# A change to a kernel

A Trainium2 kernel in raw Bass. Each change is traced through the code before it is run; then its result is given, and at the end why.

## The inputs

The reference program's inputs, by name, type and shape:

~~~text
x: float32 [32, 128, 128]
ctx_1024: float32 [32, 128, 128]
mask_BxS2_if1: int32 [32, 128]
L0_attn_W_in: float32 [128, 512]
L0_attn_conv_w: float32 [256, 1, 4]
L0_attn_conv_b: float32 [256]
L0_attn_W_x: float32 [256, 96]
L0_attn_W_dt: float32 [64, 256]
L0_attn_b_dt: float32 [256]
L0_attn_W_out: float32 [256, 128]
L0_attn_A_log: float32 [256, 16]
L0_attn_D: float32 [256]
L0_xattn_Wq: float32 [128, 128]
L0_xattn_Wk: float32 [128, 128]
L0_xattn_Wv: float32 [128, 128]
L0_xattn_Wo: float32 [128, 128]
L0_xattn_bo: float32 [128]
L0_ffn_gate_w: float32 [8, 128]
L0_ffn_w1: float32 [8, 512, 128]
L0_ffn_w2: float32 [8, 128, 512]
L0_ffn_w3: float32 [8, 512, 128]
~~~

## The kernel

This version passes the check below. Parts that the changes do not touch are left out, as marked.

~~~python
import concourse.bass as bass
from concourse import mybir
from contextlib import ExitStack
F32 = mybir.dt.float32
BF16 = mybir.dt.bfloat16
I32 = mybir.dt.int32
U32 = mybir.dt.uint32
ALU = mybir.AluOpType
ACT = mybir.ActivationFunctionType
AX = mybir.AxisListType
P = 128
B, L, D = 32, 128, 128
S = 4
G = B // S
T = S * L
DIN, NST, DTR, KCONV = 256, 16, 64, 4
H, HD = 16, 8
AHEAD = 3
E, F = 8, 512
FC = F // P
STRIDE = B * L + P
NT = (2 * B * L + E * (P - 1)) // P + 1
NT += -NT % 8
ROW = D + 2
EPS = 1e-5
NEG = -1e30
RESET = 1e25
ROUTER_LINKS, GAPS, CHOSEN = 24, 7, 11
def build(nc, a, out):
    ctx = ExitStack()
    with ctx:
        def sb(name, shape, dt=F32):
            return ctx.enter_context(nc.sbuf_tensor(name, shape, dt))
        def sem(name):
            return ctx.enter_context(nc.semaphore(name))
        ident = sb("ident", [P, P])
        identb = sb("identb", [P, P], BF16)
        w_in = sb("w_in", [P, 2 * DIN])
        w_conv = sb("w_conv", [P, KCONV, DIN])
        conv_b = sb("conv_b", [P, 2])
        w_dtl = sb("w_dtl", [P, 2, DTR])
        w_bc = sb("w_bc", [P, 2, 3, 2 * NST])
        w_dt = sb("w_dt", [DTR, DIN])
        b_dt = sb("b_dt", [P, 2])
        w_out = sb("w_out", [P, 2, D])
        a_log = sb("a_log", [P, 2, NST])
        a_neg = sb("a_neg", [P, 2, NST])
        d_col = sb("d_col", [P, 2])
        d_diag = sb("d_diag", [P, 2, P])
        sel32 = sb("sel32", [96, 2 * NST])
# ... lines 51 to 86 left out
        bu = scan[:, 0]
        hst = scan[:, 1]
        hc = sb("hc", [P, 3, 2, T])
        yg = zabs
        sx = sb("sx", [P, S, D])
        stats = sb("stats", [P, S, 6])
        mv = sb("mv", [P, S, 2])
        lnv = sb("lnv", [P, S])
        rstd = sb("rstd", [P, S])
        x1 = sb("x1", [P, S, D])
        x1b = sb("x1b", [P, S, D])
        cn = sb("cn", [P, S, D])
        cT = sb("cT", [P, T])
        rot = sb("rot", [P, 4, T])
        bc_rest = rot[0:96, 0, :]
        conv_taps = rot[:, 0:2, :].rearrange("p a t -> p (a t)").rearrange("p (k c) -> p k c", k=KCONV)
        qk = sb("qk", [P, 2, T])
        k_heads = scan[:, 0, 0:2].rearrange("p a b t -> p (a b) t")
        ao_own = scan[:, 1, 0].rearrange("p b (j q) -> p b j q", j=4)
        v = sb("v", [P, S, D])
        pad = sb("pad", [P, T])
        mbias = sb("mbias", [P, S, L], BF16)
        smax = sb("smax", [P, 2, H])
        nmax = sb("nmax", [P, 2, H])
        den = sb("den", [P, 2, H])
        prob = sb("prob", [P, 2, 4, 4, L])
        w2 = prob[:, :, :, :, :].rearrange("p a j c m -> p (a j) c m")
        pT = sb("pT", [P, 2, 4, L])
        rden = sb("rden", [P, 2, H])
        aoT = sb("aoT", [P, T])
        x1T = aoT
        x2 = sb("x2", [P, S, ROW])
        x2_all = sb("x2_all", [P, B, D])
        x2T = cT
        lg = sb("lg", [P, S, E])
        m8 = sb("m8", [P, S, 8])
        i8 = sb("i8", [P, S, 8], U32)
        idxf = sb("idxf", [P, S, 2])
        oh = sb("oh", [P, S, 2, E])
        ohb = sb("ohb", [P, S, E], BF16)
        lab = sb("lab", [P, S, E])
        fac = sb("fac", [P, S, 2, E])
        gap = sb("gap", [P, S, 2, E])
# ... lines 130 to 163 left out
        place = sb("place", [P, 8])
        dest = sb("dest", [P, 8], I32)
        yk = [x[:, :, :].rearrange("p k (s d) -> p (k s) d", s=S) for x in (du, u, sres, zabs)]
        acc = (sx, pT[:, 0])
        fstats = pT[:, 1, 0, 0:2 * S * 6].rearrange("p (b s k) -> p b s k", b=2, k=6)
        fmv = pT[:, 1, 1, 0:2 * S * 2].rearrange("p (b s k) -> p b s k", b=2, k=2)
        frstd = pT[:, 1, 2, 0:2 * S].rearrange("p (b s) -> p b s", b=2)
        fin = (x1, x1b)
        bank = [ctx.enter_context(nc.psum_tensor(f"bank{i}", [P, 512], F32)) for i in (0, 1)]
        quad = ctx.enter_context(nc.psum_tensor("quad", [P, 4, 512], F32))
        bank += [quad[:, i] for i in range(4)]
        pair = ctx.enter_context(nc.psum_tensor("pair", [P, 2, 512], F32))
        bank += [pair[:, i] for i in range(2)]
        bank = [b if i > 1 else b[:, :] for i, b in enumerate(bank)]
        y_ps = quad[:, 2:4]
        xg = nc.dram_tensor("xg", (E * STRIDE + P, ROW), F32, kind="Internal").ap()
        y2 = nc.dram_tensor("y2", (2 * B * L + (NT + 1) * P, D), F32, kind="Internal").ap()
        y2r = y2[0:2 * B * L, :].rearrange("(g s t k) d -> g t s (k d)", s=S, t=L, k=2)
        names = """passed w_load w_later w13_load pool_const dve_const act_const
        x_load ctx_load mask_load w2_load xT_ps xT_sb conv_ps res_ps u_sb sres_sb bc_ps dtl_ps bc_hi bc_res1 bc_mid_s bc3_sb dtl_sb
        z_ps zabs_sb zexp_sb softp delta_sb du_sb delta_set
        b_ps b_sb bu_sb a_ps h_sb c_ps hc_sb y_sum yg_sb o_ps
        ln_sum ln_stat ln_var ln_log ln_rstd x1_sb x1b_sb ln_part x1T_ps x1T_sb cT_ps cT_sb proj_ps v_ps v_sb rot_sb qk_sb k_heads_sb
        pad_sb mask_sb s_ps s_max s_neg p_sb rden_sb pn_sb pT_ps pT_sb pT3_sb pv_ps ao_own_sb aoT_sb wo_ps
        x2_sb x2T_ps x2T_sb lg_ps route gexp_sb rank_ps pos_sb scat x2_sent
        tail tail_store table_sb table_link
        xs_load0 xs_load1 xs_load2 xs_load3 xsT_ps xsT_sb up_ps silu_sb gate_sb gT_ps gT_sb y_ps_s y_sb place_sb dest_sb y_out0 y_out1 y_out2 y_out3
        yk_load0 yk_load1 yk_load2 yk_load3 acc_s f_sum f_stat f_var f_log f_rstd fin_sb fin_rest fin_store0 fin_store1""".split()
        s = {n: sem(n) for n in names}
        xr = a["x"].rearrange("(g s) t d -> g t s d", s=S)
        cr = a["ctx_1024"].rearrange("(g s) t d -> g t s d", s=S)
        mr = a["mask"].rearrange("(g t) -> g t", t=T)
        outr = out.rearrange("(g s) t d -> g t s d", s=S)
        block = ctx.enter_context(nc.Block())
        W_LOADS, W_LATER = [], []
        def load(dst, src):
            W_LOADS.append((dst, src))
        def load_later(dst, src):
            W_LATER.append((dst, src))
        load(w_in[:, :], a["W_in"])
        load(conv_taps, a["conv_w"].partition_broadcast(P))
        load(conv_b[:, :], a["conv_b"])
        load(w_dtl[:, :, :], a["W_x"][:, :, 0:DTR])
# ... lines 207 to 218 left out
        NW, NL = len(W_LOADS), len(W_LATER)
        def early(eng, which):
            for n in which.split():
                eng.sem_inc(s[n], 16 if n in ("fin_store0", "fin_store1") else 1)
        def plain(eng):
            eng.sem_inc(s["passed"], 1)
        @block.sync
        def _(sp):
# ... lines 227 to 232 left out
            def group_in(g, dst, src, count):
                sp.dma_start(dst[:, :, :], src[bass.ds(g, 1)].rearrange("g t s d -> (g t) s d")).then_inc(s[count], 16)
            def mask_in(g):
                sp.dma_start(mask_b[:, :], mr[bass.ds(g, 1)].rearrange("a t -> (a t)").partition_broadcast(P)).then_inc(s["mask_load"], 16)
# ... lines 237 to 240 left out
            with sp.Fori(0, G - 1) as g:
                sp.wait_ge(s["cT_ps"], g + 1)
                plain(sp)
                group_in(g + 1, cn, cr, "ctx_load")
                sp.wait_ge(s["ln_sum"], 1 + g * 2 + 1)
                plain(sp)
                group_in(g + 1, xn, xr, "x_load")
                sp.wait_ge(s["pad_sb"], 1 + g + 1)
                plain(sp)
                mask_in(g + 1)
            sp.wait_ge(s["pv_ps"], G * 4 * S)
# ... lines 252 to 260 left out
            def rows_in(j, b):
                r = sp.value_load(table[0:1, 1, bass.ds(j, 1)], min_val=0, max_val=E * STRIDE)
                sp.dma_start(xs[:, b, :], xg[bass.ds(r, P), :]).then_inc(s[f"xs_load{b}"], 16)
# ... lines 264 to 269 left out
            with sp.Fori(0, NT // 4) as it:
                for b in range(4):
                    j = it * 4 + b
                    sp.wait_ge(s["xsT_ps"], 1 + j + 4)
                    plain(sp)
                    sp.wait_ge(s["dest_sb"], j + 4)
                    plain(sp)
                    rows_in(j + 7, (b + 3) % 4)
            def results_in(g, b):
                sp.dma_start(yk[b].rearrange("p (s k) d -> p s (k d)", k=2), y2r[bass.ds(g, 1)].rearrange("g t s d -> (g t) s d")).then_inc(s[f"yk_load{b}"], 16)
            def store(g, b):
                for n in ("fin_sb", "fin_rest"):
                    sp.wait_ge(s[n], (g + 1) * (S // 2))
                    if not isinstance(g, int):
                        plain(sp)
                sp.dma_start(outr[bass.ds(g, 1)].rearrange("g t s d -> (g t) s d"), fin[b][:, :, :]).then_inc(s[f"fin_store{b}"], 16)
            for b in range(4):
# ... lines 287 to 298 left out
        def _(pool):
            g_ = nc.gpsimd
            early(pool, "pad_sb delta_sb bu_sb x2_sent")
            cs = [0]
            def link(ins):
                cs[0] += 1
                ins.then_inc(s["pool_const"], 1)
                pool.wait_ge(s["pool_const"], cs[0])
            link(g_.memset(ident[:, :], 0.0))
            link(g_.affine_select(out=ident[:, :], in_=ident[:, :], compare_op=ALU.not_equal, fill=1.0, base=0,
                                  pattern=[[-1, P]], channel_multiplier=1))
            link(g_.memset(causal[:, :], 0.0))
            link(g_.affine_select(out=causal[:, :], in_=causal[:, :], compare_op=ALU.is_ge, fill=NEG, base=0,
                                  pattern=[[-1, L]], channel_multiplier=1))
            link(g_.memset(ones_b[:, :], 1.0))
            link(g_.affine_select(out=tri[:, :], in_=ones_b[:, :], compare_op=ALU.is_gt, fill=0.0, base=0,
                                  pattern=[[1, P]], channel_multiplier=-1))
            link(g_.memset(zrow[:, :], 0.0))
            link(g_.iota(zrow[:, D:D + 1], pattern=[[1, 1]], base=2 * B * L, channel_multiplier=1, allow_small_or_imprecise_dtypes=True))
            link(g_.memset(zrow[:, D + 1:D + 2], -1.0))
            link(g_.memset(xT[:, :, :], 0.0))
            link(g_.memset(eps_col[:, :], EPS))
            link(g_.memset(one_col[:, :], 1.0))
            link(g_.memset(ones8[:, :], 1.0))
            link(g_.iota(iota8[:, :], pattern=[[1, E]], base=0, channel_multiplier=0, allow_small_or_imprecise_dtypes=True))
            link(g_.iota(base[:, :], pattern=[[STRIDE, E]], base=0, channel_multiplier=0, allow_small_or_imprecise_dtypes=True))
            link(g_.iota(erow[:, :], pattern=[[STRIDE, E]], base=0, channel_multiplier=0, allow_small_or_imprecise_dtypes=True))
            link(g_.iota(tok2[:, :], pattern=[[2 * L, S]], base=0, channel_multiplier=2, allow_small_or_imprecise_dtypes=True))
            link(g_.iota(k128[:, :], pattern=[[P, B]], base=0, channel_multiplier=0, allow_small_or_imprecise_dtypes=True))
            link(g_.iota(jrow[:, :], pattern=[[1, NT + 8]], base=0, channel_multiplier=0, allow_small_or_imprecise_dtypes=True))
            def work(g):
                pool.wait_ge(s["softp"], g + 1)
                pool.wait_ge(s["a_ps"], 1 + g * 2 * NST)
                g_.tensor_tensor(delta[:, :, :], zpos[:, :, :], zabs[:, :, :], ALU.add).then_inc(s["delta_sb"], 1)
                pool.wait_ge(s["delta_sb"], 1 + g + 1)
                g_.tensor_tensor(du[:, :, :], delta[:, :, :], u[:, :, :], ALU.mult).then_inc(s["du_sb"], 1)
                pool.wait_ge(s["du_sb"], g + 1)
                plain(pool)
                for h in range(2):
                    last = g_.memset(delta[:, h, :].rearrange("p (s t) -> p s t", s=S)[:, :, 0:1], RESET)
                    last.then_inc(s["delta_set"], 1)
                for n in range(NST):
                    pool.wait_ge(s["b_sb"], 1 + g * NST + n + 1)
                    pool.wait_ge(s["h_sb"], 1 + g * 2 * NST + max(0, 2 * n - 4))
                    g_.tensor_tensor(bu[:, n % 3], du[:, :, :], b_row[:, n % AHEAD, :].unsqueeze(1).broadcast_to((P, 2, T)),
                                     ALU.mult).then_inc(s["bu_sb"], 1)
                pool.wait_ge(s["mask_load"], g * 16 + 16)
                plain(pool)
                g_.tensor_scalar(pad[:, :], mask_b[:, :], 0.0, NEG, ALU.is_equal, ALU.mult).then_inc(s["pad_sb"], 1)
                pool.wait_ge(s["pad_sb"], 1 + g + 1)
                pool.wait_ge(s["s_ps"], 1 + g * 8)
                g_.tensor_tensor(mbias[:, :, :], pad[:, :].rearrange("p (s t) -> p s t", s=S),
                                 causal[:, :].unsqueeze(1).broadcast_to((P, S, L)), ALU.add).then_inc(s["mask_sb"], 1)
                for i in (1, 0):
                    pool.wait_ge(s["rot_sb"], g * 4 + 4 - 2 * i)
                    g_.tensor_tensor(qk[:, i, :], rot[:, 2 * i, :], rot[:, 2 * i + 1, :], ALU.add).then_inc(s["qk_sb"], 1)
                pool.wait_ge(s["x1_sb"], g * S + S)
                pool.wait_ge(s["ln_sum"], 1 + g * 2)
                g_.tensor_tensor(x1b[:, :, :], x1[:, :, :], bo_b[:, :].unsqueeze(1).broadcast_to((P, S, D)), ALU.add).then_inc(s["x1b_sb"], 1)
            def scatter(g):
                pool.wait_ge(s["pos_sb"], 1 + g + 1)
                plain(pool)
                for t in range(S):
                    for k in range(2):
                        pool.indirect_dma_start(xg[:, :], bass.IndirectOffsetOnAxis(ap=pos[:, t, k:k + 1], axis=0),
                                                x2[:, t, :], None).then_inc(s["scat"], 16)
                pool.wait_ge(s["scat"], (g + 1) * 2 * S * 16)
                pool.sem_inc(s["x2_sent"], 1)
# ... lines 367 to 372 left out
            with pool.Fori(0, NT // 8) as it:
                for b in range(8):
                    pool.wait_ge(s["y_sb"], 1 + it * 8 + b + 1)
                    plain(pool)
                    pool.indirect_dma_start(y2[:, :], bass.IndirectOffsetOnAxis(ap=dest[:, b:b + 1], axis=0),
                                            ys[:, b % 4, :], None).then_inc(s[f"y_out{b % 4}"], 16)
            with pool.Fori(0, G // 2) as it:
                for b in range(2):
                    pool.wait_ge(s["f_rstd"], 2 * it + b + 1)
                    plain(pool)
                    pool.wait_ge(s[f"fin_store{b}"], 16 + it * 16)
                    plain(pool)
                    for t in range(S // 2, S):
                        g_.tensor_scalar(fin[b][:, t, :], acc[b][:, t, :], fmv[:, b, t, 0:1], frstd[:, b, t:t + 1],
                                         ALU.subtract, ALU.mult).then_inc(s["fin_rest"], 1)
        @block.scalar
        def _(act):
            A = nc.scalar.activation
            early(act, "a_ps b_sb")
            for dst, src in W_LOADS[1::2]:
                act.dma_start(dst, src).then_inc(s["w_load"], 16)
# ... lines 394 to 397 left out
            def x_in(m):
                act.wait_ge(s["xT_ps"], m + 1)
                A(xT[:, :, KCONV - 1:], bank[7].rearrange("p (s t) -> p s t", s=S), ACT.Copy).then_inc(s["xT_sb"], 1)
            def silus(m):
                nc.scalar.preload_act_table_set("silu_and_others")
                for h in range(2):
                    act.wait_ge(s["conv_ps"], m * 2 + h + 1)
                    A(u[:, h, :], bank[h], ACT.Silu, bias=conv_b[:, h:h + 1]).then_inc(s["u_sb"], 1)
                for h in range(2):
                    act.wait_ge(s["res_ps"], m * 2 + h + 1)
                    A(sres[:, h, :], bank[6 + h], ACT.Silu).then_inc(s["sres_sb"], 1)
                nc.scalar.preload_act_table_set("natural_log_exp_and_others")
            def bc_hi(m):
                act.wait_ge(s["bc_ps"], m + 1)
                A(bc3[:, :], bank[0][0:96, :], ACT.Copy).then_inc(s["bc_hi"], 1)
                act.wait_ge(s["dtl_ps"], m + 1)
                A(dtl[:, :], bank[1][0:DTR, :], ACT.Copy).then_inc(s["dtl_sb"], 1)
            def bc_middle(m):
                act.wait_ge(s["bc_res1"], m + 1)
                A(bc_mid[:, :], bc_rest[:, :], ACT.Copy).then_inc(s["bc_mid_s"], 1)
            def step_parts(m, h):
                act.wait_ge(s["delta_sb"], 1 + m)
                act.wait_ge(s["z_ps"], m * 2 + h + 1)
                A(zabs[:, h, :], bank[1], ACT.Abs, bias=b_dt[:, h:h + 1]).then_inc(s["zabs_sb"], 1)
                A(zpos[:, h, :], bank[1], ACT.Relu, bias=b_dt[:, h:h + 1]).then_inc(s["zabs_sb"], 1)
            def step_exp(m):
                act.wait_ge(s["zabs_sb"], m * 4 + 4)
                A(zabs[:, :, :], zabs[:, :, :], ACT.Exp, scale=-1.0).then_inc(s["zexp_sb"], 1)
            def step_log(m):
                act.wait_ge(s["zexp_sb"], m + 1)
                A(zabs[:, :, :], zabs[:, :, :], ACT.Ln, bias=one_col[:, :]).then_inc(s["softp"], 1)
            def b_out(m, n):
                act.wait_ge(s["b_ps"], m * NST + n + 1)
                act.wait_ge(s["bu_sb"], 1 + m * NST + max(0, n - AHEAD + 1))
                A(b_row[:, n % AHEAD, :], bank[n % 2], ACT.Copy).then_inc(s["b_sb"], 1)
            def decay(m, n):
                for h in range(2):
                    act.wait_ge(s["h_sb"], 1 + m * 2 * NST + max(0, 2 * n + h - 1))
                    A(bank[6 + h], delta[:, h, :], ACT.Exp, scale=a_neg[:, h, n:n + 1]).then_inc(s["a_ps"], 1)
            def scan_start(m):
                for n in range(AHEAD - 1):
                    b_out(m, n)
                act.wait_ge(s["delta_set"], m * 2 + 2)
                decay(m, 0)
            def group(g, last):
                for n in range(1, NST):
                    decay(g, n)
                    if n + AHEAD - 1 < NST:
                        b_out(g, n + AHEAD - 1)
                def ln_scale(k):
                    act.wait_ge(s["ln_var"], g * 2 + k + 1)
                    A(lnv[:, :], mv[:, :, 1], ACT.Ln, bias=eps_col[:, :]).then_inc(s["ln_log"], 1)
                    act.wait_ge(s["ln_log"], g * 2 + k + 1)
                    A(rstd[:, :], lnv[:, :], ACT.Exp, scale=-0.5).then_inc(s["ln_rstd"], 1)
                def exps(t, k):
                    act.wait_ge(s["s_neg"], g * 8 + 2 * t + k + 1)
                    if t >= 2:
                        act.wait_ge(s["pT_ps"], g * 16 + 4 * (t - 2) + 2 * k + 2)
                    for h in range(8 * k, 8 * k + 8):
                        c, j = divmod(h, 4)
                        last = A(prob[:, t % 2, c, j, :], bank[2 + c][:, j * L:(j + 1) * L], ACT.Exp, bias=nmax[:, t % 2, h:h + 1],
                                 accum_out=den[:, t % 2, h:h + 1])
                    last.then_inc(s["p_sb"], 1)
                def pT_out(t, c):
                    act.wait_ge(s["pT_ps"], g * 16 + 4 * t + c + 1)
                    A(pT[:, c % 2], bank[6 + c % 2].rearrange("p (j q) -> p j q", j=4), ACT.Copy).then_inc(s["pT_sb"], 1)
                act.wait_ge(s["cT_ps"], g + 1)
                A(cT[:, :], bank[1], ACT.Copy).then_inc(s["cT_sb"], 1)
                ln_scale(0)
                act.wait_ge(s["x1T_ps"], g + 1)
                A(x1T[:, :], bank[0], ACT.Copy).then_inc(s["x1T_sb"], 1)
                if not last:
                    x_in(g + 1)
                act.wait_ge(s["v_ps"], g + 1)
                A(v[:, :, :], bank[6].rearrange("p (s d) -> p s d", s=S), ACT.Copy).then_inc(s["v_sb"], 1)
                if not last:
                    silus(g + 1)
                exps(0, 0)
                if not last:
                    bc_hi(g + 1)
                exps(0, 1)
                for t in range(S):
                    for k in range(2):
                        pT_out(t, 2 * k)
                        if k == 0:
                            pT_out(t, 1)
                        if t == 0 and not last:
                            step_parts(g + 1, k)
                            if k == 0:
                                bc_middle(g + 1)
                        if t + 1 < S:
                            exps(t + 1, k)
                        if t == 1 and not last:
                            (step_exp, step_log)[k](g + 1)
                ln_scale(1)
                if not last:
                    scan_start(g + 1)
                act.wait_ge(s["x2T_ps"], g + 1)
                A(x2T[:, :], bank[3], ACT.Copy).then_inc(s["x2T_sb"], 1)
                if not last:
                    b_out(g + 1, AHEAD - 1)
                act.wait_ge(s["route"], 1 + g * ROUTER_LINKS + GAPS)
                A(gexp[:, :, :, :], gap[:, :, :, :], ACT.Exp, scale=-1.0).then_inc(s["gexp_sb"], 1)
# ... lines 501 to 513 left out
            def x_out(j, b):
                act.wait_ge(s["xsT_ps"], 1 + j + 1)
                A(xsT[:, b, :], bank[7][:, b * P:(b + 1) * P], ACT.Copy).then_inc(s["xsT_sb"], 1)
            def silu(j, b):
                act.wait_ge(s["up_ps"], 1 + 2 * j + 1)
                A(sl[:, b, :], bank[b], ACT.Silu).then_inc(s["silu_sb"], 1)
# ... lines 520 to 526 left out
            with act.Fori(0, NT // 2) as it:
                for b in range(2):
                    j = it * 2 + b
                    act.wait_ge(s["gT_ps"], j + 1)
                    A(gT[:, b], bank[4 + b].rearrange("p (c n) -> p c n", c=FC), ACT.Copy).then_inc(s["gT_sb"], 1)
                    x_out(j + 3, 1 - b)
                    silu(j + 2, b)
# ... lines 534 to 543 left out
        def _(dve):
            v_ = nc.vector
            TT = v_.tensor_tensor
            early(dve, "ln_sum h_sb hc_sb acc_s route pos_sb gate_sb y_sb")
            dve.wait_ge(s["pool_const"], 19)
            v_.tensor_copy(identb[:, :], ident[:, :]).then_inc(s["dve_const"], 1)
# ... lines 550 to 552 left out
            v_.tensor_reduce(out=own[:, :], in_=hot[:, :].rearrange("p (c j) -> p j c", c=4), axis=AX.X, op=ALU.add).then_inc(s["dve_const"], 1)
            v_.tensor_copy(sel[:, :, :], sel32[:, :].unsqueeze(2).broadcast_to((96, 2 * NST, P))).then_inc(s["dve_const"], 1)
            dve.wait_ge(s["w_load"], 16 * NW)
            TT(w_conv[:, :, :], conv_taps, w_in[:, 0:DIN].unsqueeze(1).broadcast_to((P, KCONV, DIN)), ALU.mult).then_inc(s["dve_const"], 1)
            for h in range(2):
                last = v_.tensor_scalar(d_diag[:, h, :], ident[:, :], d_col[:, h:h + 1], None, ALU.mult)
            last.then_inc(s["dve_const"], 1)
            dve.wait_ge(s["act_const"], 1)
            v_.tensor_scalar(a_neg[:, :, :], a_neg[:, :, :], -1.0, None, ALU.mult).then_inc(s["dve_const"], 1)
            dve.wait_ge(s["dve_const"], 8)
            def layer_norm(src, res, dst, g, k, added=range(S)):
                r = slice(added[0], S)
                TT(sx[:, r, :], src[:, r, :], res[:, r, :], ALU.add).then_inc(s["ln_sum"], 1)
                dve.wait_ge(s["ln_sum"], 1 + g * 2 + k + 1)
                for t in added:
                    end = v_.bn_stats(stats[:, t, :], sx[:, t, :])
                end.then_inc(s["ln_stat"], 1)
                dve.wait_ge(s["ln_stat"], g * 2 + k + 1)
                plain(dve)
                for t in range(S):
                    end = v_.bn_aggr(mv[:, t, :], stats[:, t, :])
                end.then_inc(s["ln_var"], 1)
                dve.wait_ge(s["ln_rstd"], g * 2 + k + 1)
                for t in range(S):
                    v_.tensor_scalar(dst[:, t, 0:D], sx[:, t, :], mv[:, t, 0:1], rstd[:, t:t + 1], ALU.subtract, ALU.mult).then_inc(s[("x1_sb", "x2_sb")[k]], 1)
            def bc_residue(m):
                dve.wait_ge(s["bc_hi"], m + 1)
                TT(bc_rest[:, :], bank[0][0:96, :], bc3[:, :], ALU.subtract).then_inc(s["bc_res1"], 1)
            def bc_low(m):
                dve.wait_ge(s["bc_mid_s"], m + 1)
                TT(bc3[64:96, :], bc_rest[64:96, :], bc_mid[64:96, :], ALU.subtract).then_inc(s["bc3_sb"], 1)
                v_.tensor_copy(bc3[32:64, :], bc_mid[32:64, :]).then_inc(s["bc3_sb"], 1)
            def states(m, n):
                dve.wait_ge(s["hc_sb"], 1 + m * NST + max(0, n - 2))
                for h in range(2):
                    dve.wait_ge(s["a_ps"], 1 + m * 2 * NST + 2 * n + h + 1)
                    dve.wait_ge(s["bu_sb"], 1 + m * NST + n + 1)
                    v_.tensor_tensor_scan(hst[:, n % 3, h, :], bank[6 + h], bu[:, n % 3, h, :], 0.0, ALU.mult, ALU.add).then_inc(s["h_sb"], 1)
            def group(g, last):
                def times_c(n):
                    dve.wait_ge(s["h_sb"], 1 + g * 2 * NST + 2 * n + 2)
                    dve.wait_ge(s["c_ps"], g * NST + n + 1)
                    dve.wait_ge(s["y_sum"], 1 + g * NST + max(0, n - 2))
                    TT(hc[:, n % 3], hst[:, n % 3], bank[2 + n % 2].unsqueeze(1).broadcast_to((P, 2, T)), ALU.mult).then_inc(s["hc_sb"], 1)
                for n in range(2, NST):
                    times_c(n - 2)
                    states(g, n)
                times_c(NST - 2)
                times_c(NST - 1)
                dve.wait_ge(s["y_sum"], 1 + g * NST + NST)
                dve.wait_ge(s["sres_sb"], g * 2 + 2)
                TT(yg[:, :, :], y_ps, sres[:, :, :], ALU.mult).then_inc(s["yg_sb"], 1)
                dve.wait_ge(s["o_ps"], g + 1)
                layer_norm(bank[0].rearrange("p (s d) -> p s d", s=S), xn, x1, g, 0)
                for n, i in enumerate((2, 3, 0, 1)):
                    bk = 2 + i
                    dve.wait_ge(s["proj_ps"], g * 4 + n + 1)
                    TT(rot[:, i, :].rearrange("p (s t) -> p s t", s=S), bank[bk].rearrange("p (s t) -> p s t", s=S),
                       rope[:, i, :].unsqueeze(1).broadcast_to((P, S, L)), ALU.mult).then_inc(s["rot_sb"], 1)
                dve.wait_ge(s["qk_sb"], g * 2 + 2)
                for j in range(4):
                    v_.tensor_scalar(k_heads[:, j, :], qk[:, 1, :], own[:, j:j + 1], None, ALU.mult).then_inc(s["k_heads_sb"], 1)
                def maxima(t, k):
                    sc = quad[:, 2 * k:2 * k + 2].rearrange("p c (j m) -> p (c j) m", j=4)
                    hs = slice(8 * k, 8 * k + 8)
                    dve.wait_ge(s["s_ps"], 1 + g * 8 + 2 * t + k + 1)
                    v_.tensor_reduce(out=smax[:, t % 2, hs], in_=sc, axis=AX.X, op=ALU.max).then_inc(s["s_max"], 1)
                    dve.wait_ge(s["s_max"], g * 8 + 2 * t + k + 1)
                    v_.tensor_scalar(nmax[:, t % 2, hs], smax[:, t % 2, hs], -1.0, None, ALU.mult).then_inc(s["s_neg"], 1)
                def normed(t, k):
                    hs = slice(8 * k, 8 * k + 8)
                    dve.wait_ge(s["p_sb"], g * 8 + 2 * t + k + 1)
                    v_.reciprocal(rden[:, t % 2, hs], den[:, t % 2, hs]).then_inc(s["rden_sb"], 1)
                    dve.wait_ge(s["rden_sb"], g * 8 + 2 * t + k + 1)
                    pr = prob[:, t % 2, 2 * k:2 * k + 2].rearrange("p c j m -> p (c j) m")
                    TT(pr, pr, rden[:, t % 2, hs].unsqueeze(2).broadcast_to((P, 8, L)), ALU.mult).then_inc(s["pn_sb"], 1)
                def pT_out(t):
                    dve.wait_ge(s["pT_ps"], g * 16 + 4 * t + 4)
                    v_.tensor_copy(pT[:, 1], bank[7].rearrange("p (j q) -> p j q", j=4)).then_inc(s["pT3_sb"], 1)
                def own_heads(t):
                    dve.wait_ge(s["pv_ps"], g * 4 * S + 4 * t + 4)
                    TT(ao_own[:, t % 2], bank[t % 2].rearrange("p (j q) -> p j q", j=4), own[:, :].unsqueeze(2).broadcast_to((P, 4, L)),
                       ALU.mult).then_inc(s["ao_own_sb"], 1)
                    dve.wait_ge(s["ao_own_sb"], g * S + t + 1)
                    v_.tensor_reduce(out=aoT[:, t * L:(t + 1) * L], in_=ao_own[:, t % 2].rearrange("p j q -> p q j"), axis=AX.X,
                                     op=ALU.add).then_inc(s["aoT_sb"], 1)
                for k in range(2):
                    maxima(0, k)
                if not last:
                    bc_residue(g + 1)
                for k in range(2):
                    normed(0, k)
                for t in range(S):
                    if t + 1 < S:
# ... lines 647 to 651 left out
                        normed(t + 1, 0)
                        if t == 0 and not last:
                            bc_low(g + 1)
                        normed(t + 1, 1)
# ... lines 656 to 660 left out
                dve.wait_ge(s["ln_part"], g + 1)
                plain(dve)
                for t in range(S - 1):
                    v_.bn_stats(stats[:, t, :], sx[:, t, :])
# ... lines 665 to 669 left out
                def step(ins, wait=True):
                    c[0] += 1
                    ins.then_inc(s["route"], 1)
                    if wait:
                        dve.wait_ge(s["route"], 1 + g * ROUTER_LINKS + c[0])
                def both(x):
                    return x.unsqueeze(2).broadcast_to((P, S, 2, E))
                dve.wait_ge(s["x2_sb"], g * S + S)
                step(v_.tensor_copy(x2_all[:, bass.ds(g * S, S), :], x2[:, :, 0:D]), False)
# ... lines 679 to 731 left out
            def tlink(ins):
                k[0] += 1
                ins.then_inc(s["table_link"], 1)
                dve.wait_ge(s["table_link"], k[0])
# ... lines 736 to 751 left out
            def gate(j, b):
                dve.wait_ge(s["up_ps"], 1 + 2 * j + 2)
                dve.wait_ge(s["silu_sb"], j + 1)
                TT(gg[:, b, :], sl[:, b, :], bank[2 + b], ALU.mult).then_inc(s["gate_sb"], 1)
            def destinations(j, load, turn, slot):
                dve.wait_ge(s[f"xs_load{load}"], turn * 16 + 16)
                second = xs[:, load, D + 1:D + 2]
                v_.tensor_scalar(spare[:, slot:slot + 1], second, 0.0, j128[:, bass.ds(j, 1)], ALU.is_lt, ALU.mult)
                v_.scalar_tensor_tensor(place[:, slot:slot + 1], second, t_e[:, bass.ds(j, 1)], xs[:, load, D:D + 1],
                                        ALU.is_equal, ALU.add).then_inc(s["place_sb"], 1)
                dve.wait_ge(s["place_sb"], j + 1)
                TT(dest[:, slot:slot + 1], spare[:, slot:slot + 1], place[:, slot:slot + 1], ALU.add).then_inc(s["dest_sb"], 1)
            def eight_tiles(it):
                for b in range(8):
                    j = it * 8 + b
                    gate(j + 2, b % 2)
                    dve.wait_ge(s["y_ps_s"], j + 1)
                    if not (isinstance(it, int) and b < 4):
                        dve.wait_ge(s[f"y_out{b % 4}"], (2 * it + b // 4) * 16)
                    v_.tensor_copy(ys[:, b % 4, :], bank[6][:, b % 2 * P:(b % 2 + 1) * P]).then_inc(s["y_sb"], 1)
                    destinations(j + 3, (b + 3) % 4, 2 * it + (b + 3) // 4, (b + 3) % 8)
# ... lines 773 to 779 left out
            def combine(g, load, turn):
                b = load % 2
                dve.wait_ge(s[f"yk_load{load}"], (turn + 1) * 16)
                if not (isinstance(g, int) and g < 2):
                    dve.wait_ge(s["fin_sb"], (g - 1) * (S // 2))
                    dve.wait_ge(s["fin_rest"], (g - 1) * (S // 2))
                for k in range(2):
                    for t in range(S):
                        src = x2_all[:, bass.ds(g * S + t, 1), :].rearrange("p a d -> p (a d)") if k == 0 else acc[b][:, t, :]
                        v_.scalar_tensor_tensor(acc[b][:, t, :], yk[load][:, 2 * t + k, :],
                                                gates_all[:, bass.ds(g * S + t, 1), k], src, ALU.mult, ALU.add).then_inc(s["acc_s"], 1)
                    dve.wait_ge(s["acc_s"], 1 + g * 2 * S + (k + 1) * S)
                for t in range(S):
                    end = v_.bn_stats(fstats[:, b, t, :], acc[b][:, t, :])
                end.then_inc(s["f_stat"], 1)
                dve.wait_ge(s["f_stat"], g + 1)
                plain(dve)
                for t in range(S):
                    end = v_.bn_aggr(fmv[:, b, t, :], fstats[:, b, t, :])
                end.then_inc(s["f_var"], 1)
            def last_norm(g, b, turn):
                dve.wait_ge(s["f_rstd"], g + 1)
                dve.wait_ge(s[f"fin_store{b}"], 16 + turn * 16)
                for t in range(S // 2):
                    v_.tensor_scalar(fin[b][:, t, :], acc[b][:, t, :], fmv[:, b, t, 0:1], frstd[:, b, t:t + 1],
                                     ALU.subtract, ALU.mult).then_inc(s["fin_sb"], 1)
            def four_groups(it, first=False):
                for b in range(4):
                    combine(4 * it + b, b, it)
                    if not (first and b == 0):
                        last_norm(4 * it + b - 1, (b + 1) % 2, 2 * it + (b - 1) // 2)
            four_groups(0, True)
# ... lines 812 to 815 left out
        def _(pe):
            MM = nc.tensor.matmul
            TR = nc.tensor.transpose
            early(pe, "s_ps xsT_ps up_ps y_sum")
            pe.wait_ge(s["w_load"], 16 * NW)
            pe.wait_ge(s["dve_const"], 8)
            def x_t(m):
                pe.wait_ge(s["x_load"], m * 16 + 16)
                for t in range(S):
                    last = TR(bank[7][:, t * L:(t + 1) * L], xn[:, t, :], ident[:, :])
                last.then_inc(s["xT_ps"], 1)
            def conv(m):
                pe.wait_ge(s["xT_sb"], m + 1)
                for h in range(2):
                    for k in range(KCONV):
                        last = MM(bank[h].rearrange("p (s t) -> p s t", s=S), w_conv[:, k, h * P:(h + 1) * P], xT[:, :, k:k + L],
                                  start=(k == 0), stop=(k == KCONV - 1))
                    last.then_inc(s["conv_ps"], 1)
            def res(m):
                for h in range(2):
                    MM(bank[6 + h].rearrange("p (s t) -> p s t", s=S), w_in[:, DIN + h * P:DIN + (h + 1) * P], xT[:, :, KCONV - 1:],
                       start=True, stop=True).then_inc(s["res_ps"], 1)
            def bc_dtl(m):
                pe.wait_ge(s["u_sb"], m * 2 + 2)
                for h in range(2):
                    last = MM(bank[0][0:96, :], w_bc[:, h].rearrange("p r n -> p (r n)"), u[:, h, :], start=(h == 0), stop=(h == 1))
                last.then_inc(s["bc_ps"], 1)
                for h in range(2):
                    last = MM(bank[1][0:DTR, :], w_dtl[:, h, :], u[:, h, :], start=(h == 0), stop=(h == 1))
                last.then_inc(s["dtl_ps"], 1)
            def steps(m, h):
                pe.wait_ge(s["dtl_sb"], m + 1)
                if h:
                    pe.wait_ge(s["zabs_sb"], m * 4 + 2)
                MM(bank[1], w_dt[:, h * P:(h + 1) * P], dtl[:, :], start=True, stop=True).then_inc(s["z_ps"], 1)
            def row_b(m, n):
                pe.wait_ge(s["b_sb"], 1 + m * NST + max(0, n - 1))
                MM(bank[n % 2], sel[:, n, :], bc3[:, :], start=True, stop=True).then_inc(s["b_ps"], 1)
            def scan_start(m):
                pe.wait_ge(s["bc3_sb"], m * 2 + 2)
                row_b(m, 0)
                row_b(m, 1)
                for h in range(2):
                    MM(bank[4 + h], d_diag[:, h, :], u[:, h, :], start=True, stop=False, skip_group_check=True)
            def group(g, final):
                def row_c(n):
                    pe.wait_ge(s["hc_sb"], 1 + g * NST + max(0, n - 1))
                    MM(bank[2 + n % 2], sel[:, NST + n, :], bc3[:, :], start=True, stop=True).then_inc(s["c_ps"], 1)
                pe.wait_ge(s["pos_sb"], 1 + g)
                row_c(0)
                row_c(1)
                for n in range(NST):
                    if n + AHEAD + 1 < NST:
                        row_b(g, n + AHEAD + 1)
                    if n + 2 < NST:
                        row_c(n + 2)
                    pe.wait_ge(s["hc_sb"], 1 + g * NST + n + 1)
                    for h in range(2):
                        last = MM(bank[4 + h], ident[:, :], hc[:, n % 3, h, :], start=False, stop=(n == NST - 1), skip_group_check=True)
                    last.then_inc(s["y_sum"], 1)
                pe.wait_ge(s["yg_sb"], g + 1)
                for t in range(S):
                    for h in range(2):
                        last = MM(bank[0][:, t * D:(t + 1) * D], yg[:, h, t * L:(t + 1) * L], w_out[:, h, :], start=(h == 0), stop=(h == 1))
                last.then_inc(s["o_ps"], 1)
                pe.wait_ge(s["ctx_load"], g * 16 + 16)
                for t in range(S):
                    last = TR(bank[1][:, t * L:(t + 1) * L], cn[:, t, :], ident[:, :])
                last.then_inc(s["cT_ps"], 1)
                pe.wait_ge(s["cT_sb"], g + 1)
                MM(bank[4], wkT[:, :], cT[:, :], start=True, stop=True).then_inc(s["proj_ps"], 1)
                MM(bank[5], wkrT[:, :], cT[:, :], start=True, stop=True).then_inc(s["proj_ps"], 1)
                for t in range(S):
                    last = MM(bank[6][:, t * D:(t + 1) * D], cT[:, t * L:(t + 1) * L], wvT[:, :], start=True, stop=True)
                last.then_inc(s["v_ps"], 1)
                pe.wait_ge(s["x1_sb"], g * S + S)
                for t in range(S):
                    last = TR(bank[0][:, t * L:(t + 1) * L], x1[:, t, :], ident[:, :])
                last.then_inc(s["x1T_ps"], 1)
                if not final:
                    x_t(g + 1)
                pe.wait_ge(s["x1T_sb"], g + 1)
                MM(bank[2], wqT[:, :], x1T[:, :], start=True, stop=True).then_inc(s["proj_ps"], 1)
                MM(bank[3], wqrT[:, :], x1T[:, :], start=True, stop=True).then_inc(s["proj_ps"], 1)
                if not final:
                    conv(g + 1)
                    pe.wait_ge(s["v_sb"], g + 1)
# ... lines 903 to 905 left out
                def scores(t, k):
                    if t:
                        pe.wait_ge(s["p_sb"], g * 8 + 2 * (t - 1) + k + 1)
                    for c in (2 * k, 2 * k + 1):
                        o = bank[2 + c].rearrange("p (j m) -> p j m", j=4)
                        MM(o, identb[:, :], mbias[:, t, :].unsqueeze(1).broadcast_to((P, 4, L)), start=True, stop=False)
                        r = slice(32 * c, 32 * c + 32)
                        last = MM(o, qk[r, 0, t * L:(t + 1) * L], k_heads[r, :, t * L:(t + 1) * L], start=False, stop=True)
                    last.then_inc(s["s_ps"], 1)
                def head_t(t, c):
                    pe.wait_ge(s["pn_sb"], g * 8 + 2 * t + c // 2 + 1)
                    if c == 1 and t:
                        pe.wait_ge(s["pT3_sb"], g * S + t)
                    elif c != 1 and (c or t):
                        pe.wait_ge(s["pT_sb"], g * 12 + 3 * t + (0, 0, 1, 2)[c])
                    for j in range(4):
                        last = TR(bank[6 + c % 2][:, j * L:(j + 1) * L], prob[:, t % 2, c, j, :], ident[:, :])
                    last.then_inc(s["pT_ps"], 1)
                def head_v(t, c):
                    if c == 3:
                        pe.wait_ge(s["pT3_sb"], g * S + t + 1)
                    else:
                        pe.wait_ge(s["pT_sb"], g * 12 + 3 * t + c + 1)
                    if c == 0 and t >= 2:
                        pe.wait_ge(s["ao_own_sb"], g * S + t - 1)
                    r = slice(32 * c, 32 * c + 32)
                    MM(bank[t % 2][r, :], v[:, t, r], pT[:, c % 2].rearrange("p j q -> p (j q)"), start=True, stop=True).then_inc(s["pv_ps"], 1)
                def out_proj(ts, b):
                    pe.wait_ge(s["aoT_sb"], g * S + ts[-1] + 1)
                    for t in ts:
                        last = MM(bank[b][:, t * D:(t + 1) * D], aoT[:, t * L:(t + 1) * L], woT[:, :], start=True, stop=True)
                    last.then_inc(s["wo_ps"], 1)
                pe.wait_ge(s["k_heads_sb"], g * 4 + 4)
                scores(0, 0)
                scores(0, 1)
                if not final:
                    bc_dtl(g + 1)
                    pe.wait_ge(s["sres_sb"], g * 2 + 4)
                pe.wait_ge(s["v_sb"], g + 1)
                for t in range(S):
# ... lines 946 to 948 left out
                    head_t(t, 1)
                    if t == 0 and not final:
                        steps(g + 1, 0)
                        pe.wait_ge(s["bc_res1"], g + 2)
# ... lines 953 to 1003 left out
            def rows_t(j, b, turn, load):
                pe.wait_ge(s[f"xs_load{load}"], turn * 16 + 16)
                pe.wait_ge(s["xsT_sb"], j)
                TR(bank[7][:, b * P:(b + 1) * P], xs[:, load, 0:D], ident[:, :]).then_inc(s["xsT_ps"], 1)
            def up(j, b):
                e = pe.value_load(table[0:1, 0, bass.ds(j, 1)], min_val=0, max_val=E - 1)
                pe.wait_ge(s["xsT_sb"], j + 1)
                MM(bank[b], xsT[:, b, :], w1[:, bass.ds(e, 1), :].rearrange("p a f -> p (a f)"), start=True, stop=True).then_inc(s["up_ps"], 1)
                MM(bank[2 + b], xsT[:, b, :], w3[:, bass.ds(e, 1), :].rearrange("p a f -> p (a f)"), start=True, stop=True).then_inc(s["up_ps"], 1)
            def gated_t(j, b):
                pe.wait_ge(s["gate_sb"], 1 + j + 1)
                for c in range(FC):
                    last = TR(bank[4 + b][:, c * P:(c + 1) * P], gg[:, b, c * P:(c + 1) * P], ident[:, :])
                last.then_inc(s["gT_ps"], 1)
            def down(j, b):
                e = pe.value_load(table[0:1, 0, bass.ds(j, 1)], min_val=0, max_val=E - 1)
                pe.wait_ge(s["gT_sb"], j + 1)
                pe.wait_ge(s["y_sb"], 1 + j)
                for c in range(FC):
                    last = MM(bank[6][:, b * P:(b + 1) * P], gT[:, b, c, :], w2[:, bass.ds(e, 1), c, :].rearrange("p a d -> p (a d)"),
                              start=(c == 0), stop=(c == FC - 1))
                last.then_inc(s["y_ps_s"], 1)
# ... lines 1026 to 1041 left out
def kernel(**inputs):
# ... lines 1043 to 1048 left out
    def halves(w):
        return c(np.moveaxis(w.reshape((2, 128) + w.shape[1:]), 0, 1))
# ... lines 1051 to 1053 left out
    cos = np.repeat(np.tile(np.cos(ang).T, (H, 1)), 2, axis=0)
    sin = np.repeat(np.tile(np.sin(ang).T, (H, 1)), 2, axis=0)
# ... lines 1056 to 1070 left out
    aps = {k: nc.dram_tensor(f"in_{k}", v.shape, mb.dt.from_np(v.dtype), kind="ExternalInput").ap() for k, v in arrays.items()}
    o = nc.dram_tensor("out_0", (B, L, D), mb.dt.float32, kind="ExternalOutput").ap()
# ... lines 1073 to 1076 left out
~~~

## The check

Each version is built for the chip and then run in the instruction-level simulator with its race detector on. The run must end, and the outputs must be finite and agree with the reference within bounds. A version can fail by a data race, a semaphore race, a deadlock, NaN or inf, wrong values, a read of memory that it has not written, or a refusal by the build. The simulator fills memory that was never written with NaN and refuses most reads of bytes that still belong to an earlier tile.

## Change 1, to the kernel above

~~~diff
--- before.py
+++ after.py
@@ -26,6 +26,12 @@
 NEG = -1e30
 RESET = 1e25
 ROUTER_LINKS, GAPS, CHOSEN = 24, 7, 11
+ON_POOL = (1, 5, 9, 13)
+NDVE = NST - len(ON_POOL)
+def by_dve(n):
+    return sum(i not in ON_POOL for i in range(n + 1))
+def by_pool(n):
+    return sum(i in ON_POOL for i in range(n + 1))
 def build(nc, a, out):
     ctx = ExitStack()
     with ctx:
@@ -105,6 +111,7 @@
         ao_own = scan[:, 1, 0].rearrange("p b (j q) -> p b j q", j=4)
         v = sb("v", [P, S, D])
         pad = sb("pad", [P, T])
+        c_row = pad
         mbias = sb("mbias", [P, S, L], BF16)
         smax = sb("smax", [P, 2, H])
         nmax = sb("nmax", [P, 2, H])
@@ -182,7 +189,7 @@
         names = """passed w_load w_later w13_load pool_const dve_const act_const
         x_load ctx_load mask_load w2_load xT_ps xT_sb conv_ps res_ps u_sb sres_sb bc_ps dtl_ps bc_hi bc_res1 bc_mid_s bc3_sb dtl_sb
         z_ps zabs_sb zexp_sb softp delta_sb du_sb delta_set
-        b_ps b_sb bu_sb a_ps h_sb c_ps hc_sb y_sum yg_sb o_ps
+        b_ps b_sb bu_sb a_ps h_sb c_ps c_sb hc_sb hcp_sb y_sum yg_sb o_ps
         ln_sum ln_stat ln_var ln_log ln_rstd x1_sb x1b_sb ln_part x1T_ps x1T_sb cT_ps cT_sb proj_ps v_ps v_sb rot_sb qk_sb k_heads_sb
         pad_sb mask_sb s_ps s_max s_neg p_sb rden_sb pn_sb pT_ps pT_sb pT3_sb pv_ps ao_own_sb aoT_sb wo_ps
         x2_sb x2T_ps x2T_sb lg_ps route gexp_sb rank_ps pos_sb scat x2_sent
@@ -326,6 +333,12 @@
             link(g_.iota(tok2[:, :], pattern=[[2 * L, S]], base=0, channel_multiplier=2, allow_small_or_imprecise_dtypes=True))
             link(g_.iota(k128[:, :], pattern=[[P, B]], base=0, channel_multiplier=0, allow_small_or_imprecise_dtypes=True))
             link(g_.iota(jrow[:, :], pattern=[[1, NT + 8]], base=0, channel_multiplier=0, allow_small_or_imprecise_dtypes=True))
+            def times_c(g, n):
+                pool.wait_ge(s["h_sb"], 1 + g * 2 * NST + 2 * n + 2)
+                pool.wait_ge(s["c_sb"], g * len(ON_POOL) + by_pool(n))
+                pool.wait_ge(s["y_sum"], 1 + g * NST + max(0, n - 2))
+                g_.tensor_tensor(hc[:, n % 3], hst[:, n % 3], c_row[:, :].unsqueeze(1).broadcast_to((P, 2, T)),
+                                 ALU.mult).then_inc(s["hcp_sb"], 1)
             def work(g):
                 pool.wait_ge(s["softp"], g + 1)
                 pool.wait_ge(s["a_ps"], 1 + g * 2 * NST)
@@ -342,6 +355,11 @@
                     pool.wait_ge(s["h_sb"], 1 + g * 2 * NST + max(0, 2 * n - 4))
                     g_.tensor_tensor(bu[:, n % 3], du[:, :, :], b_row[:, n % AHEAD, :].unsqueeze(1).broadcast_to((P, 2, T)),
                                      ALU.mult).then_inc(s["bu_sb"], 1)
+                    if n - 3 in ON_POOL:
+                        times_c(g, n - 3)
+                times_c(g, ON_POOL[-1])
+                pool.wait_ge(s["hcp_sb"], (g + 1) * len(ON_POOL))
+                plain(pool)
                 pool.wait_ge(s["mask_load"], g * 16 + 16)
                 plain(pool)
                 g_.tensor_scalar(pad[:, :], mask_b[:, :], 0.0, NEG, ALU.is_equal, ALU.mult).then_inc(s["pad_sb"], 1)
@@ -440,7 +458,14 @@
                 act.wait_ge(s["delta_set"], m * 2 + 2)
                 decay(m, 0)
             def group(g, last):
+                def c_out(n):
+                    act.wait_ge(s["c_ps"], g * NST + n + 1)
+                    if by_pool(n) > 1:
+                        act.wait_ge(s["hcp_sb"], g * len(ON_POOL) + by_pool(n) - 1)
+                    A(c_row[:, :], bank[2 + n % 2], ACT.Copy).then_inc(s["c_sb"], 1)
                 for n in range(1, NST):
+                    if n - 1 in ON_POOL:
+                        c_out(n - 1)
                     decay(g, n)
                     if n + AHEAD - 1 < NST:
                         b_out(g, n + AHEAD - 1)
@@ -583,7 +608,10 @@
                 TT(bc3[64:96, :], bc_rest[64:96, :], bc_mid[64:96, :], ALU.subtract).then_inc(s["bc3_sb"], 1)
                 v_.tensor_copy(bc3[32:64, :], bc_mid[32:64, :]).then_inc(s["bc3_sb"], 1)
             def states(m, n):
-                dve.wait_ge(s["hc_sb"], 1 + m * NST + max(0, n - 2))
+                if n >= 3 and n - 3 in ON_POOL:
+                    dve.wait_ge(s["hcp_sb"], m * len(ON_POOL) + by_pool(n - 3))
+                else:
+                    dve.wait_ge(s["hc_sb"], 1 + m * NDVE + by_dve(n - 3))
                 for h in range(2):
                     dve.wait_ge(s["a_ps"], 1 + m * 2 * NST + 2 * n + h + 1)
                     dve.wait_ge(s["bu_sb"], 1 + m * NST + n + 1)
@@ -595,7 +623,8 @@
                     dve.wait_ge(s["y_sum"], 1 + g * NST + max(0, n - 2))
                     TT(hc[:, n % 3], hst[:, n % 3], bank[2 + n % 2].unsqueeze(1).broadcast_to((P, 2, T)), ALU.mult).then_inc(s["hc_sb"], 1)
                 for n in range(2, NST):
-                    times_c(n - 2)
+                    if n - 2 not in ON_POOL:
+                        times_c(n - 2)
                     states(g, n)
                 times_c(NST - 2)
                 times_c(NST - 1)
@@ -859,7 +888,10 @@
                     MM(bank[4 + h], d_diag[:, h, :], u[:, h, :], start=True, stop=False, skip_group_check=True)
             def group(g, final):
                 def row_c(n):
-                    pe.wait_ge(s["hc_sb"], 1 + g * NST + max(0, n - 1))
+                    if n >= 2 and n - 2 in ON_POOL:
+                        pe.wait_ge(s["c_sb"], g * len(ON_POOL) + by_pool(n - 2))
+                    else:
+                        pe.wait_ge(s["hc_sb"], 1 + g * NDVE + by_dve(n - 2))
                     MM(bank[2 + n % 2], sel[:, NST + n, :], bc3[:, :], start=True, stop=True).then_inc(s["c_ps"], 1)
                 pe.wait_ge(s["pos_sb"], 1 + g)
                 row_c(0)
@@ -869,7 +901,10 @@
                         row_b(g, n + AHEAD + 1)
                     if n + 2 < NST:
                         row_c(n + 2)
-                    pe.wait_ge(s["hc_sb"], 1 + g * NST + n + 1)
+                    if n in ON_POOL:
+                        pe.wait_ge(s["hcp_sb"], g * len(ON_POOL) + by_pool(n))
+                    else:
+                        pe.wait_ge(s["hc_sb"], 1 + g * NDVE + by_dve(n))
                     for h in range(2):
                         last = MM(bank[4 + h], ident[:, :], hc[:, n % 3, h, :], start=False, stop=(n == NST - 1), skip_group_check=True)
                     last.then_inc(s["y_sum"], 1)
~~~

### Trace

1. Hunks in order.
 - Constants: ON_POOL = (1, 5, 9, 13), NDVE = 12, counters `by_dve` and `by_pool`.
 - `c_row = pad`: a [P, 512] F32 SBUF alias, no new space.
 - Semaphores `c_sb` and `hcp_sb`.
 - Pool: `times_c` (reads `hst`, `c_row`; writes `hc`), its calls in `work`, and a wait on `hcp_sb`.
 - Activation: `c_out` copies bank[2 + n % 2] to `c_row`.
 - Vector: `states` picks `hcp_sb` or `hc_sb`; `group` skips `times_c` for n in ON_POOL.
 - Tensor: the waits in `row_c` and before the y sums pick between `c_sb`, `hcp_sb` and `hc_sb`.

2. Counters. `by_dve(n)` counts indices 0..n outside ON_POOL: by_dve(-3) = by_dve(-1) = 0, by_dve(0) = 1, by_dve(2) = 2, by_dve(4) = 4, by_dve(15) = 12. `by_pool` gives 1, 2, 3, 4 at 1, 5, 9, 13. `hc_sb` keeps its early 1 and gains 12 per group, so `1 + g * NDVE + by_dve(n)` fits. `c_sb` and `hcp_sb` have no early increment and are waited on without the leading 1; each gains 4 per group, from one engine only (Activation, Pool). The printed semaphore names come to about 130, below the 256 on the core, of which some are reserved.

3. Operands. Pool's `g_.tensor_tensor(hc[:, n % 3], hst[:, n % 3], c_row...broadcast_to((P, 2, T)))` has shape (P, 2, 512) throughout, F32, all SBUF. The Trainium skill's PSUM page bars GpSimd from PSUM; here the C row passes through an Activation copy first, and Activation may read PSUM. Each Pool core works on its own 16 partitions, so nothing crosses cores.

4. Does Pool read `c_row` before it is filled, or does Activation overwrite it early? Pool n = 1 in group 0 waits `c_sb` >= 1, which is `c_out(1)`. `c_out(5)` waits `hcp_sb` >= 1, so Pool's read for n = 1 has completed; `c_out(13)` waits >= 3. In group 1, `c_out(1)` waits on no `hcp_sb`, since by_pool(1) = 1. The previous accesses of those bytes are Pool's: times_c(13), the pad write, and the mbias read that increments `mask_sb`. Activation reaches group 1 after `exps`, which wait on `s_neg`, from `s_max`, from `s_ps`, whose matmuls read `mbias`. The Tensor wait on `mask_sb` is presumably in the left-out lines 903 to 905, and the diff does not touch it. That chain puts the mbias read before the overwrite.

5. Does the pad write clash with the C rows of the same group? Before `g_.tensor_scalar(pad...)`, Pool executes `pool.wait_ge(s["hcp_sb"], (g + 1) * len(ON_POOL))`, so its own four reads are complete. The fourth C row write was observed through `c_sb` inside times_c(13). Both hazards are ordered.

6. PSUM bank of the C row. ON_POOL holds only odd n, so Activation always reads bank[3]. row_c(3) overwrites bank[3] after row 1: n - 2 = 1 is in ON_POOL, so it waits `c_sb` >= 1. row_c(7) waits >= 2, row_c(15) waits >= 4. For row_c(5), n - 2 = 3, it waits `hc_sb` >= 1 + by_dve(3) = 4, the early one plus n = 0, 2, 3. Activation reads row 5 only after `c_ps` >= 6, hence after Vector finished row 3. Vector's row 7 needs `c_ps` 8, after `c_sb` 2. Two engines never hold bank[3] together.

7. `hst` slots. states(4) overwrites hst[:, 1], last read by Pool n = 1, and waits `hcp_sb` >= 1. states(8) waits >= 2 for n = 5 and states(12) waits >= 3 for n = 9. states(5) waits `hc_sb` >= 3, covering n = 2. What covers n = 13, in slot 1, whose next writer is states(g+1, 1)? Of `hcp_sb` and `hc_sb` it waits only on `hc_sb` >= 1 + 12(g+1). However, Vector had already passed `y_sum` >= 1 + 16(g+1), and the y sum of 13 follows Tensor's wait on `hcp_sb` 4. The same wait also orders `ao_own`, which aliases hst[:, 0], after Pool's n = 9 read.

8. `hc` slots across engines. Pool n = 5 writes hc[:, 2] after `y_sum` >= 1 + 3, so the n = 2 sum has read it. Vector n = 4 writes hc[:, 1] after `y_sum` >= 3, so Pool's n = 1 product has been consumed. Vector n = 8 waits 7, covering n = 5. Pool n = 1 in group 1 waits `y_sum` >= 17, all sums of group 0. Tensor reads slot n after `hcp_sb` or `hc_sb` reaches exactly that product's count: n = 1 gives 1, n = 2 gives 1 + 2, n = 13 gives 4, n = 15 gives 13.

9. Is there a cycle at the start? Vector states(4) needs Pool times_c(1), queued behind bu(4). bu(4) needs `b_sb` 6, from b_out(4) in Activation's n = 2 trip, behind c_out(1) and decay(2). c_out(1) needs row_c(1), issued before Tensor's loop. decay(2) needs `h_sb` up to 1 + 4, states(1). b_out(4) needs row_b(4), in Tensor's n = 0 trip, before its wait for hc(0). hc(0) is Vector's n = 2 trip, ahead of states(4). All lead backwards.

10. Middle trip. Pool times_c(5) sits behind bu(8), which needs b_out(8) in Activation's n = 6 trip, behind c_out(5) and decay(6). c_out(5) needs row_c(5), Tensor's n = 3 trip, which needs Vector hc(3), and `hcp_sb` 1. decay(6) needs states(5), whose bu(5) follows times_c(1). row_b(8) is in Tensor's n = 4 trip, before the n = 5 wait on `hcp_sb` 2. Vector's times_c(6), in front of states(8), needs the y sum of 3 and `c_ps` 7, both before Tensor's n = 5 wait. No loop closes.

11. Last trips. times_c(13) is called after bu(15). bu(15) needs states(12) and b_out(15), Activation's n = 13 trip. states(12) waits `hcp_sb` 3, behind bu(12). c_out(13) is in the n = 14 trip, needs row_c(13) from Tensor's n = 11 trip and `hcp_sb` 3. decay(14) needs states(13). Tensor n = 13 issues row_c(15) after `c_sb` 4, then waits `hcp_sb` 4. Vector's times_c(14) and times_c(15) wait `y_sum` for sums 11 and 12. Everything ends. Pool calls are times_c at n = 4, 8, 12 and after the loop: four, matching (g + 1) * 4.

12. Group boundary: c_out(1) of group g+1 now ties Activation to Tensor's `pos_sb` wait of group g. Routing takes `gexp_sb`, which Activation issued earlier in group g. Pool's scatter placement is left out, but Pool's work already depended on `pos_sb` indirectly through `hc_sb`, `h_sb` and `b_sb`. No new cycle appears.

13. Weighing: no fault follows from the printed lines. The riskiest access is Activation's first `c_row` write of each later group over `pad`, ordered through `s_ps` and `s_neg` after `mask_sb`. The wait `pool.wait_ge(s["hcp_sb"], (g + 1) * len(ON_POOL))` closes the opposite direction. The remaining doubt is an unseen alias of `pad` or an unseen `hc_sb` wait with the old count. The forecast is a pass.

Verdict before the run: it passes the check (chance of passing: 88 in 100).

### Result

The version passed the check. It also gave the right result on a Trainium2 chip.

## Why change 1 passed

A near version failed with a data race:

~~~text
RaceCondition: Single-core race (core 0)
WRITE(pad) without proper synchronization with prior op WRITE(pad) which is Activation instruction #68, but this WRITE is only synchronized with Activation instructions through #67.
Prior Instruction I-1211 : ACT Activation wait:S[hcp_sb]>=R[Activation_tmp_1208] out=[dt.float32@pad_set:[[512, 128], [1, 512]]] in=[dt.float32@quad_set+512:[[2048, 128], [1, 512]], 0, 1, 0] func=ActivationFunctionType.Copy  update:S[c_sb]++1
[cut]
~~~

From that version to this one:

~~~diff
--- before.py
+++ after.py
@@ -358,4 +358,7 @@
                     if n - 3 in ON_POOL:
                         times_c(g, n - 3)
+                times_c(g, ON_POOL[-1])
+                pool.wait_ge(s["hcp_sb"], (g + 1) * len(ON_POOL))
+                plain(pool)
                 pool.wait_ge(s["mask_load"], g * 16 + 16)
                 plain(pool)
~~~

`c_row = pad` makes one buffer serve two engines. Activation's `c_out` fills it four times per group, and Pool later in the same group overwrites it with `g_.tensor_scalar(pad[:, :], ...)`.

The tightest spot is the last fill, `c_out(13)`. Activation issues it in its n = 14 trip, straight after `b_out(15)` of the n = 13 trip. Pool's last `bu` product waits for `b_out(15)` and for `h_sb` up to states(12), so for nothing later than `b_out(15)` on Activation. What orders the pad write after `c_out(13)` is `times_c(g, ON_POOL[-1])`, which waits for `c_sb` at g * 4 + 4. The following `pool.wait_ge(s["hcp_sb"], (g + 1) * len(ON_POOL))` then holds the pad write until Pool's own read of `c_row` has finished.

The near version lacks both lines. Its message names the Pool write of pad against an Activation Copy from `quad_set+512`, which is bank[3], updating `c_sb`: #68, with synchronisation only through #67. That fits `c_out(13)` and `b_out(15)` (likely; the message prints no n).

The rule, an unordered write after a write, comes from the message. The near version would also make only three `hcp_sb` increments per group, while Tensor's n = 13 trip waits for four; that hang is not run.

The trace in hindsight. The forecast was right. Step 5 decided it: it names the fourth fill seen through `c_sb` inside `times_c(13)` and the `hcp_sb` wait before the pad write, the very lines the near version lacks.

One count is off. Step 2 says the names "come to about 130"; the printed list holds 123, still below the 256 on the core, of which some are reserved. The other counts recompute as written.

Step 4 rested on left-out lines for Tensor's wait on `mask_sb`, and step 12 left the scatter placement open. Step 13 kept a doubt about an unseen alias of `pad` or a stale `hc_sb` wait. The passing run settles these for the simulator, and the chip run gave the right result. Step 13 ranked the next group's first fill as riskiest; the near version broke at the last fill of the same group.

To carry over. When a buffer is reused as a staging row filled by another engine, check that the later overwrite waits for the last fill as well as the last read, including the trip peeled out after the loop.
